# Recommendation forward: embedding lookup, pairwise dot products, three-layer MLP

A Trainium2 kernel in raw Bass, and a series of changes to it. Each change is traced through the code, then its result is given.

The batch is cut into 8 halves of 256 samples, each made of two tiles, and every engine runs its own instruction stream over the halves, with the first half and the last half's MLP placed outside the loops. Most embedding rows are fetched by indirect DMAs from the Pool queue through `index`, while six small tables are looked up by one-hot matmuls against tables split into high and low parts. The tensor engine turns gathered rows into `embT`, forms the dot products in `dots_ps`, and runs the three layers of the previous half in `misc_ps` between them. The scalar and vector engines share the draining of PSUM, and the vector engine also builds the one-hot masks and stages the next half's rows of `ids_sb` into `index`. Counting semaphores such as `index_ready`, `gathered`, `turn_full`, `h1_ready` and `misc_full` order all of it, with thresholds that grow with the half.

## The inputs

The reference program's inputs, by name, type and shape:

~~~text
r_dense_features: float32 [2048, 128]
ids: int32 [2048, 26]
tbl_0: float32 [125000, 128]
tbl_1: float32 [1250, 128]
tbl_2: float32 [1250, 128]
tbl_3: float32 [1250, 128]
tbl_4: float32 [1250, 128]
tbl_5: float32 [12500, 128]
tbl_6: float32 [1000, 128]
tbl_7: float32 [12500, 128]
tbl_8: float32 [1000, 128]
tbl_9: float32 [1250, 128]
tbl_10: float32 [1000, 128]
tbl_11: float32 [1000, 128]
tbl_12: float32 [12500, 128]
tbl_13: float32 [1250, 128]
tbl_14: float32 [12500, 128]
tbl_15: float32 [12500, 128]
tbl_16: float32 [12500, 128]
tbl_17: float32 [1000, 128]
tbl_18: float32 [1250, 128]
tbl_19: float32 [1000, 128]
tbl_20: float32 [12500, 128]
tbl_21: float32 [1000, 128]
tbl_22: float32 [12500, 128]
tbl_23: float32 [1250, 128]
tbl_24: float32 [1250, 128]
tbl_25: float32 [1000, 128]
W_top1: float32 [607, 512]
b_top1: float32 [512]
W_top2: float32 [512, 256]
b_top2: float32 [256]
W_top3: float32 [256, 1]
~~~

## The kernel

This version passes the check below.

~~~python
from contextlib import ExitStack
import concourse.bass as bass
from concourse import mybir
BATCH, TABLES, D = 2048, 26, 128
HALF, TILE, SPG = 256, 128, 4
JT = TILE // SPG
GPH = HALF // SPG
NHALF = BATCH // HALF
SLOTS = TABLES + 1
COLS = TABLES
ROWS = 32
PAIRS = TABLES * (TABLES + 1) // 2
CPAIRS = COLS // 2
MERGED = sum(TABLES - 1 - c for c in range(0, COLS, 2))
REST = MERGED - 128
POS = 128 + 64
FCH = 3
FK = [128, 128, 64 + REST]
H1, H2 = 512, 256
M1, M2 = H1 // 128, H2 // 128
HOT_ROWS = 1000
HOT_CH = 8
HOT_K = HOT_ROWS // HOT_CH
HOT = [6, 8, 10, 11, 17, 19]
EARLY = [21, 25]
GATHERED = [t for t in range(TABLES) if t not in HOT + EARLY] + EARLY
ORDER = GATHERED + HOT
NG, NH, NE = len(GATHERED), len(HOT), len(EARLY)
TGROUPS = [list(range(a, min(a + 4, NG))) for a in range(0, NG, 4)]
GR = len(TGROUPS)
GB = JT // 4
UNITS = 3
HB = (NH + 1) // 2
TURNS = "a" * GR + "avavavav"[:GR]
RAW = 3
BACK, PAIR, LAYER1, LAYER2, LAYER3, USES = 0, 4, 6, 8, 9, 10
DRAINS = "aaaa" "vv" "aa" "a" "v"
def drained_before(i):
    return DRAINS[:i].count("v"), DRAINS[:i].count("a")
def turned_before(u):
    return TURNS[:u].count("v"), TURNS[:u].count("a")
def width(cp):
    return TABLES - 1 - 2 * cp
def first_merged(cp):
    return sum(width(i) for i in range(cp))
def build(nc, ids_tiles, ids_hot, ids_early, dense_t, tables, w1_dense, w1_pairs, b1, w2, b2, w3, y):
    fp32, f32r, i32 = mybir.dt.float32, mybir.dt.float32r, mybir.dt.int32
    ALU, ACT = mybir.AluOpType, mybir.ActivationFunctionType
    ctx = ExitStack()
    with ctx:
        def sb(name, shape, dt=fp32):
            return ctx.enter_context(nc.sbuf_tensor(name, shape, dt))
        def sem(name):
            return ctx.enter_context(nc.semaphore(name))
        ids_sb = sb("ids_sb", [128, 2 * NHALF + 2, TABLES], i32)
        index = sb("index", [128, 2, TABLES], i32)
        ids_cast = sb("ids_cast", [128, NH * HALF], i32)
        ids_cast_early = sb("ids_cast_early", [128, NE * HALF], i32)
        dense = sb("dense", [D, HALF])
        dense_hi, dense_lo = sb("dense_hi", [D, HALF], f32r), sb("dense_lo", [D, HALF], f32r)
        emb = sb("emb", [128, 2, NG * D])
        embT = sb("embT", [D, 2, JT, SPG, ROWS])
        onehot = sb("onehot", [128, UNITS, HOT_CH, HALF], f32r)
        hot_hi = sb("hot_hi", [HOT_K, NH, HOT_CH * D], f32r)
        hot_lo = sb("hot_lo", [HOT_K, NH, HOT_CH * D], f32r)
        row_id = sb("row_id", [128, HOT_CH])
        row_id_i = sb("row_id_i", [128, HOT_CH], i32)
        dots = sb("dots", [128, COLS, GPH])
        pairs_all = sb("pairs_all", [128, HOT_CH * D])
        pairs = pairs_all[:, 0:SPG * POS].rearrange("p (s f) -> p s f", s=SPG)
        pairs_hi, pairs_lo = sb("pairs_hi", [128, FCH, HALF], f32r), sb("pairs_lo", [128, FCH, HALF], f32r)
        w1d_hi, w1d_lo = sb("w1d_hi", [128, H1], f32r), sb("w1d_lo", [128, H1], f32r)
        w1p_hi, w1p_lo = sb("w1p_hi", [128, FCH * H1], f32r), sb("w1p_lo", [128, FCH * H1], f32r)
        w2_hi, w2_lo = sb("w2_hi", [128, M1 * H2], f32r), sb("w2_lo", [128, M1 * H2], f32r)
        w3s = sb("w3s", [128, M2])
        b1s = sb("b1s", [128, M1])
        b2s = sb("b2s", [128, M2])
        h1 = sb("h1", [128, M1 * HALF])
        h1_hi, h1_lo = sb("h1_hi", [128, M1 * HALF], f32r), sb("h1_lo", [128, M1 * HALF], f32r)
        h2 = sb("h2", [128, M2, HALF])
        ys = sb("ys", [128, NHALF * 2])
        ident = sb("ident", [128, 128])
        early_hi = [h1_hi] + [sb(f"early_hi{e}", [HOT_K, HOT_CH * D], f32r) for e in range(1, NE)]
        early_lo = [h1_lo] + [sb(f"early_lo{e}", [HOT_K, HOT_CH * D], f32r) for e in range(1, NE)]
        scrap = sb("scrap", [1, 4])
        raw = [dots[:, :, :].rearrange("p c g -> p (c g)"), pairs_all, h1]
        def bank(name):
            return ctx.enter_context(nc.psum_tensor(name, [128, 512], fp32))
        turn_ps = [bank(f"turn_ps{i}") for i in range(2)]
        hot_ps = [bank(f"hot_ps{i}") for i in range(2)]
        dots_ps = [bank(f"dots_ps{i}") for i in range(2)]
        misc_ps = [bank(f"misc_ps{i}") for i in range(2)]
        s_ids, s_out = sem("s_ids"), sem("s_out")
        s_cast_first = sem("s_cast_first")
        s_index = sem("s_index")
        s_consts = sem("s_consts")
        s_dense = sem("s_dense")
        s_cast = [sem(f"s_cast{i}") for i in range(2)]
        s_raw = [sem(f"s_raw{i}") for i in range(RAW)]
        s_fold = sem("s_fold")
        s_ident, s_rowid, s_rowid_f = sem("s_ident"), sem("s_rowid"), sem("s_rowid_f")
        split_hi, split_lo = sem("split_hi"), sem("split_lo")
        index_ready = [sem(f"index_ready{t}") for t in range(2)]
        gathered = [sem(f"gathered{t}") for t in range(2)]
        turn_full = sem("turn_full")
        turned_v, turned_a = sem("turned_v"), sem("turned_a")
        dense_in = sem("dense_in")
        dense_split_hi, dense_split = sem("dense_split_hi"), sem("dense_split")
        onehot_ready, hot_done = sem("onehot_ready"), sem("hot_done")
        s_cast_early, early_ready, early_done = sem("s_cast_early"), sem("early_ready"), sem("early_done")
        early_in = sem("early_in")
        hot_in = sem("hot_in")
        dots_full = sem("dots_full")
        dots_v, dots_a = sem("dots_v"), sem("dots_a")
        misc_full = sem("misc_full")
        misc_v, misc_a = sem("misc_v"), sem("misc_a")
        pairs_hi_ready = sem("pairs_hi_ready")
        h1_hi_ready, h1_ready = sem("h1_hi_ready"), sem("h1_ready")
        end_full, end_v, end_a, end_hi, end_lo = (sem(f"end_{x}") for x in ("full", "v", "a", "hi", "lo"))
        END_BACK = misc_ps + turn_ps
        END_PAIR, END_LAYER1 = misc_ps, [ps[:, 0:HALF] for ps in hot_ps + dots_ps]
        END_LAYER2, END_LAYER3 = [ps[:, 0:HALF] for ps in turn_ps], misc_ps[0]
        END_H1, END_H2, END_Y = 2, 5, 6
        block = ctx.enter_context(nc.Block())
        def rows(slot, first, count):
            return embT[:, slot, :, :, first:first + count]
        def dots_part(t, b, s):
            at = t * JT + 4 * b
            return dots[32 * s:32 * s + 32, :, at:at + 4]
        def dots_bank(b, s):
            v = dots_ps[b % 2][32 * s:32 * s + 32, :].rearrange("p (g c) -> p c g", g=4)
            return v[:, s * 32:s * 32 + COLS, :]
        jobs = [(n % RAW, HOT_K, HOT_CH * D, hot_hi[:, n, :], hot_lo[:, n, :]) for n in range(NH)]
        jobs += [((NH + e) % RAW, HOT_K, HOT_CH * D, early_hi[e][0:HOT_K, :], early_lo[e][0:HOT_K, :]) for e in range(NE)]
        jobs.append((2, 128, M1 * H2, w2_hi[:, :], w2_lo[:, :]))
        jobs.append((1, 128, 2 * H1, w1p_hi[:, 0:2 * H1], w1p_lo[:, 0:2 * H1]))
        jobs.append((2, FK[2], H1, w1p_hi[0:FK[2], 2 * H1:3 * H1], w1p_lo[0:FK[2], 2 * H1:3 * H1]))
        jobs.append((1, 128, H1, w1d_hi[:, :], w1d_lo[:, :]))
        TJ, NJ, FOLD = NH + NE, len(jobs), len(jobs) - 1
        def staged(eng, j):
            slot, parts, size = jobs[j][:3]
            eng.wait_ge(s_raw[slot], 16 * sum(job[0] == slot for job in jobs[:j + 1]))
            if j == FOLD:
                eng.wait_ge(s_fold, 1)
            return raw[slot][0:parts, 0:size]
        @block.sync
        def _(sp):
            def load_cast(part, half, first=0):
                a, b = (first * HALF, UNITS * HALF) if part == 0 else (UNITS * HALF, NH * HALF)
                src = ids_hot[bass.ds(half, 1), a:b]
                sp.dma_start(ids_cast[:, a:b], bass.AP(src.tensor, src.offset, [[0, 128], [1, b - a]]))\
                  .then_inc(s_cast[part], 16)
            def load_dense(half):
                sp.dma_start(dense[:, :], dense_t[bass.ds(half, 1), :, :].rearrange("a d n -> d (a n)"))\
                  .then_inc(s_dense, 16)
            sources = [tables[t].rearrange("(p c) d -> p (c d)", c=HOT_CH) for t in HOT + EARLY]
            sources.append(w2.rearrange("(a p) n -> p a n", p=128))
            sources.append(w1_pairs[0:256, :].rearrange("(a p) n -> p a n", a=2))
            sources.append(w1_pairs[256:, :])
            sources.append(w1_dense.rearrange("(a p) n -> p a n", a=2))
            def load_job(j):
                slot, parts, size = jobs[j][:3]
                before = [i for i in range(j) if jobs[i][0] == slot]
                if before:
                    sp.wait_ge(split_lo, before[-1] + 1)
                if j == FOLD:
                    size = 2 * H1
                out = raw[slot][0:parts, 0:size]
                if len(sources[j].shape) == 3:
                    out = out.rearrange("p (a n) -> p a n", a=sources[j].shape[1])
                sp.dma_start(out, sources[j]).then_inc(s_raw[slot], 16)
            sp.dma_start(index[:, :, :], ids_tiles[:, 0:2, :]).then_inc(s_index, 16)
            sp.dma_start(ids_cast[:, 0:HALF], bass.AP(ids_hot.tensor, ids_hot.offset, [[0, 128], [1, HALF]]))\
              .then_inc(s_cast_first, 16)
            load_job(0)
            load_cast(0, 0, 1)
            load_job(1)
            load_cast(1, 0)
            load_job(2)
            sp.dma_start(ids_sb[:, 0:2 * NHALF, :], ids_tiles).then_inc(s_ids, 16)
            load_dense(0)
            sp.dma_start(w3s[:, :], w3).then_inc(s_consts, 16)
            sp.dma_start(b1s[:, :], b1).then_inc(s_consts, 16)
            sp.dma_start(b2s[:, :], b2).then_inc(s_consts, 16)
            sp.dma_start(ids_cast_early[:, :], bass.AP(ids_early.tensor, ids_early.offset, [[0, 128], [1, NE * HALF]]))\
              .then_inc(s_cast_early, 16)
            for j in range(3, TJ):
                load_job(j)
                if j == 3:
                    sp.wait_ge(onehot_ready, UNITS)
                    load_cast(0, 1)
            for j in range(TJ, NJ):
                load_job(j)
            with sp.Fori(0, NHALF) as k:
                sp.wait_ge(onehot_ready, NH * (k + 1))
                load_cast(1, k + 1)
                sp.wait_ge(dense_split, k + 1)
                load_dense(k + 1)
                sp.wait_ge(onehot_ready, NH * (k + 1) + UNITS)
                load_cast(0, k + 2)
            sp.wait_ge(end_v, END_Y)
            sp.dma_start(y, ys[:, :]).then_inc(s_out, 16)
            sp.wait_ge(s_out, 16)
            sp.wait_ge(s_cast[0], 16 * (NHALF + 2))
            sp.wait_ge(s_cast[1], 16 * (NHALF + 1))
            sp.wait_ge(s_dense, 16 * (NHALF + 1))
        @block.gpsimd
        def _(pool):
            pool.iota(row_id_i[:, :], [[1, HOT_CH]], base=0, channel_multiplier=HOT_CH).then_inc(s_rowid, 1)
            pool.memset(ident[:, :], 0.0).then_inc(s_ident, 1)
            pool.wait_ge(s_ident, 1)
            pool.affine_select(out=ident[:, :], in_=ident[:, :], compare_op=ALU.not_equal, fill=1.0,
                               base=0, pattern=[[-1, 128]], channel_multiplier=1).then_inc(s_ident, 1)
            def gather(k, t, tables_of_half):
                if tables_of_half is GATHERED:
                    pool.wait_ge(index_ready[t], k)
                else:
                    pool.wait_ge(s_index, 16)
                pool.nop(nofuse=True)
                for n, table in enumerate(tables_of_half):
                    pool.indirect_dma_start(
                        emb[:, t, n * D:(n + 1) * D], None, tables[table],
                        bass.IndirectOffsetOnAxis(index[:, t, table:table + 1], 0)).then_inc(gathered[t], 16)
            for t in range(2):
                gather(0, t, GATHERED[:NG - NE])
            with pool.Fori(1, NHALF) as k:
                for t in range(2):
                    gather(k, t, GATHERED)
        @block.tensor
        def _(pe):
            def hot(k, n, first):
                b = n // 2
                if n % 2 == 0:
                    pe.wait_ge(hot_in, HB * k + b + 1)
                if first:
                    pe.wait_ge(split_lo, n + 1)
                pe.wait_ge(onehot_ready, NH * k + n + 1)
                out = hot_ps[b % 2][:, (n % 2) * HALF:(n % 2 + 1) * HALF]
                look_up(out, hot_hi[:, n, :], hot_lo[:, n, :], n % UNITS).then_inc(hot_done, 1)
            def look_up(out, high, low, unit):
                for c in range(HOT_CH):
                    for part in (high, low):
                        mm = nc.tensor.matmul(out, part[:, c * D:(c + 1) * D], onehot[0:HOT_K, unit, c, :],
                                              start=(c == 0 and part is high),
                                              stop=(c == HOT_CH - 1 and part is low))
                return mm
            def early():
                for e in range(NE):
                    n = NH + e
                    if n % 2 == 0:
                        pe.wait_ge(hot_in, n // 2 + 1)
                    pe.wait_ge(split_lo, n + 1)
                    pe.wait_ge(early_ready, e + 1)
                    look_up(hot_ps[n // 2 % 2][:, HALF * (n % 2):HALF * (n % 2 + 1)], early_hi[e][0:HOT_K, :],
                            early_lo[e][0:HOT_K, :], n % UNITS).then_inc(early_done, 1)
            def turn_drained(k, u):
                done, engine = turned_before(u % (2 * GR) + 1), TURNS[u]
                at, count = ("va".index(engine), TURNS.count(engine))
                pe.wait_ge((turned_v, turned_a)[at], count * (k - 1 if u < 0 else k) + done[at])
            def turn(k, t, first, last, is_first=False):
                if first == 0:
                    pe.wait_ge(gathered[t], 16 * (NG - NE) if is_first else 16 * NG * (k + 1) - 16 * NE)
                for g, group in list(enumerate(TGROUPS))[first:last]:
                    u = t * GR + g
                    if u >= 2 or not is_first:
                        turn_drained(k, u - 2)
                    for m, n in enumerate(group):
                        if is_first and n == NG - NE:
                            break
                        mm = nc.tensor.transpose(turn_ps[u % 2][:, m * 128:(m + 1) * 128],
                                                 emb[:, t, n * D:(n + 1) * D], ident[:, :])
                    mm.then_inc(turn_full, 1)
            def gram(k, t):
                done = turned_before(GR * (t + 1))
                if t == 1:
                    pe.wait_ge(turned_v, TURNS.count("v") * k + done[0])
                pe.wait_ge(turned_a, TURNS.count("a") * k + done[1])
                pe.wait_ge(dense_in, k + 1)
                pe.wait_ge(hot_in, HB * (k + 1) + 2)
                for b in range(GB):
                    u = t * GB + b
                    pe.wait_ge(dots_v, 2 * GB * k + u + 1)
                    pe.wait_ge(dots_a, 2 * GB * k + u + 1)
                    for m in range(4):
                        group = embT[:, t, 4 * b + m, :, :]
                        out = dots_ps[b % 2][:, m * 128:(m + 1) * 128].rearrange("p (s c) -> p s c", s=SPG)
                        mm = nc.tensor.matmul(out[:, :, 0:COLS], group.rearrange("d s r -> d (s r)"),
                                              group[:, :, 0:COLS], start=True, stop=True)
                    mm.then_inc(dots_full, 1)
            def misc_bank(q, i):
                before = (i - 2) % USES
                done = drained_before(before + 1)
                at = 1 if DRAINS[before] == "a" else 0
                n = DRAINS.count(DRAINS[before])
                pe.wait_ge((misc_v, misc_a)[at], n * q + (1 if i < 2 else done[at] + 1))
                return misc_ps[i % 2]
            def misc_drained(q, i):
                done = drained_before(i)
                pe.wait_ge(misc_v, DRAINS.count("v") * q + done[0] + 1)
                pe.wait_ge(misc_a, DRAINS.count("a") * q + done[1] + 1)
            def back(q, i):
                if i == 0:
                    pe.wait_ge(dots_v, 2 * GB * (q + 1) + 2)
                    pe.wait_ge(dots_a, 2 * GB * (q + 1) + 2)
                back_into(misc_bank(q, BACK + i), i).then_inc(misc_full, 1)
            def back_into(ps, i):
                for m, cp in enumerate(range(4 * i, min(4 * i + 4, CPAIRS))):
                    mm = nc.tensor.transpose(ps[:, m * 128:(m + 1) * 128],
                                             dots[:, 2 * cp:2 * cp + 2, :].rearrange("p c g -> p (c g)"), ident[:, :])
                return mm
            def pair(q, i):
                if i == 0:
                    misc_drained(q, PAIR)
                pair_into(misc_bank(q, PAIR + i), i).then_inc(misc_full, 1)
            def pair_into(ps, i):
                if i == 0:
                    for s in range(SPG):
                        mm = nc.tensor.transpose(ps[:, s * 128:(s + 1) * 128], pairs[:, s, 0:128], ident[:, :])
                else:
                    for s in reversed(range(SPG)):
                        nc.tensor.transpose(ps[0:FK[2], s * GPH:(s + 2) * GPH], pairs[:, s, 64:MERGED], ident[:, :])
                    for s in range(SPG):
                        mm = nc.tensor.transpose(ps[0:64, (s + 1) * GPH:(s + 3) * GPH], pairs[:, s, 128:POS], ident[:, :])
                return mm
            def product(out, terms, start=True, stop=True):
                for n, (w, x) in enumerate(terms):
                    mm = nc.tensor.matmul(out, w, x, start=start and n == 0, stop=stop and n == len(terms) - 1)
                return mm
            def three(w_hi, w_lo, x_hi, x_lo):
                return [(w_hi, x_hi), (w_lo, x_hi), (w_hi, x_lo)]
            def terms1(m, f):
                cols = slice(m * 128, (m + 1) * 128)
                if f == 0:
                    return three(w1d_hi[:, cols], w1d_lo[:, cols], dense_hi[:, :], dense_lo[:, :])
                f, n = f - 1, FK[f - 1]
                cols = slice(f * H1 + m * 128, f * H1 + (m + 1) * 128)
                return three(w1p_hi[0:n, cols], w1p_lo[0:n, cols], pairs_hi[0:n, f, :], pairs_lo[0:n, f, :])
            def terms2(m, c):
                cols, x = slice(c * H2 + m * 128, c * H2 + (m + 1) * 128), slice(c * HALF, (c + 1) * HALF)
                return three(w2_hi[:, cols], w2_lo[:, cols], h1_hi[:, x], h1_lo[:, x])
            def layer1(q, m):
                if m == 0:
                    misc_drained(q, LAYER1)
                    pe.wait_ge(split_lo, NJ)
                    pe.wait_ge(dense_split, q + 1)
                i = LAYER1 + m // 2
                ps = misc_bank(q, i) if m % 2 == 0 else misc_ps[i % 2]
                mm = product(ps[:, m % 2 * HALF:(m % 2 + 1) * HALF],
                             [term for f in range(FCH + 1) for term in terms1(m, f)])
                if m % 2:
                    mm.then_inc(misc_full, 1)
            def layer2(q, m, first, last):
                if m == 0:
                    pe.wait_ge(h1_ready, M1 * (q + 1))
                    misc_bank(q, LAYER2)
                mm = product(misc_ps[LAYER2 % 2][:, m * HALF:(m + 1) * HALF],
                             [term for c in range(first, last) for term in terms2(m, c)],
                             start=(first == 0), stop=(last == M1))
                if m == M2 - 1 and last == M1:
                    mm.then_inc(misc_full, 1)
            def layer3(q):
                misc_drained(q, LAYER3)
                final(misc_bank(q, LAYER3)).then_inc(misc_full, 1)
            def final(ps):
                for a in range(2):
                    for c in range(M2):
                        mm = nc.tensor.matmul(ps[:, a:a + 1], h2[:, c, a * 128:(a + 1) * 128], w3s[:, c:c + 1],
                                              start=(c == 0), stop=(c == M2 - 1))
                return mm
            def half(k, first):
                q = None if first else k - 1
                for n in range(4):
                    hot(k, n, first)
                    if not first:
                        back(q, n)
                for n in range(4, NH):
                    hot(k, n, first)
                    if not first and n < 6:
                        pair(q, n - 4)
                for m, groups in enumerate(((0, 2), (2, 4), (4, GR))):
                    turn(k, 0, *groups, first)
                    if not first:
                        layer1(q, m)
                if first:
                    early()
                else:
                    layer1(q, 3)
                if first:
                    pe.wait_ge(early_in, 1)
                gram(k, 0)
                if not first:
                    layer2(q, 0, 0, M1)
                turn(k, 1, 0, 2, first)
                if not first:
                    layer2(q, 1, 0, 2)
                turn(k, 1, 2, 4, first)
                if not first:
                    layer2(q, 1, 2, M1)
                turn(k, 1, 4, GR, first)
                gram(k, 1)
                if not first:
                    layer3(q)
            pe.wait_ge(s_ident, 2)
            half(0, True)
            pe.wait_ge(s_consts, 48)
            with pe.Fori(1, NHALF) as k:
                half(k, False)
            pe.wait_ge(dots_v, 2 * GB * NHALF + 2)
            pe.wait_ge(dots_a, 2 * GB * NHALF + 2)
            misc_drained(NHALF - 1, 0)
            for i, ps in enumerate(END_BACK):
                back_into(ps, i).then_inc(end_full, 1)
            pe.wait_ge(dense_split, NHALF)
            for m in range(M1):
                product(END_LAYER1[m], terms1(m, 0), stop=False)
            pe.wait_ge(end_v, 2)
            pe.wait_ge(end_a, 2)
            for i, ps in enumerate(END_PAIR):
                pair_into(ps, i).then_inc(end_full, 1)
            pe.wait_ge(end_hi, 1)
            for m in range(M1):
                product(END_LAYER1[m], terms1(m, 1)[:2] + terms1(m, 2)[:2], start=False, stop=False)
            pe.wait_ge(end_lo, 2)
            for m in range(M1):
                product(END_LAYER1[m], terms1(m, 3) + terms1(m, 1)[2:] + terms1(m, 2)[2:], start=False)\
                    .then_inc(end_full, 1)
            for c in range(M1):
                for part in range(2):
                    pe.wait_ge((end_hi, end_lo)[part], 2 + c + 1)
                    for m in range(M2):
                        terms = terms2(m, c)[2:] if part else terms2(m, c)[:2]
                        mm = product(END_LAYER2[m], terms, start=(c == 0 and not part), stop=(c == M1 - 1 and part == 1))
                        if c == M1 - 1 and part:
                            mm.then_inc(end_full, 1)
            pe.wait_ge(end_v, END_H2)
            pe.wait_ge(end_a, END_H2)
            final(END_LAYER3).then_inc(end_full, 1)
        def turn_copy(eng, copy, k, t, g, is_first=False):
            u, group = t * GR + g, TGROUPS[g]
            eng.wait_ge(turn_full, 2 * GR * k + u + 1)
            w = len(group) - (NE if is_first and g == GR - 1 else 0)
            v = turn_ps[u % 2][:, 0:w * 128].rearrange("d (f s j) -> d j s f", f=w, s=SPG)
            copy(rows(t, 1 + group[0], w), v).then_inc(turned_v if TURNS[u] == "v" else turned_a, 1)
        def misc_wait(eng, q, i):
            eng.wait_ge(misc_full, USES * q + i + 1)
        def back_out(eng, copy, q, i):
            misc_wait(eng, q, i)
            pairs_from(copy, misc_ps[i % 2], i).then_inc(misc_v if DRAINS[i] == "v" else misc_a, 1)
        def pairs_from(copy, ps, i):
            cps = range(4 * i, min(4 * i + 4, CPAIRS))
            for m, cp in enumerate(cps):
                v = ps[:, m * 128:(m + 1) * 128].rearrange("g (s r) -> g s r", s=SPG)
                at = first_merged(cp)
                copy(pairs[:, :, at:at + width(cp)], v[:, :, 2 * cp + 2:2 * cp + 2 + width(cp)])
            v = ps[0:GPH, 8 * i + 1:8 * i + 2]
            at = MERGED + 4 * i
            v = bass.AP(v.tensor, v.offset, [v.ap[0], [ROWS, SPG], [128 + 2, len(cps)]])
            return copy(pairs[0:GPH, :, at:at + len(cps)], v)
        def pair_bank(i, ps=None):
            ps = ps or misc_ps[(PAIR + i) % 2]
            if i == 0:
                return (ps[:, :].rearrange("p (s f g) -> p f s g", s=SPG, f=2),
                        *(x[:, 0:2, :].rearrange("p f (s g) -> p f s g", s=SPG) for x in (pairs_hi, pairs_lo)))
            return ps[0:FK[2], GPH:GPH + HALF], pairs_hi[0:FK[2], 2, :], pairs_lo[0:FK[2], 2, :]
        @block.scalar
        def _(act):
            def copy(out, in_):
                return nc.scalar.activation(out, in_, ACT.Copy)
            def split(j):
                data = staged(act, j)
                copy(jobs[j][3], data).then_inc(split_hi, 1)
            def hot_out(k, b):
                w = min(2, NH - 2 * b)
                act.wait_ge(hot_done, NH * k + 2 * b + w)
                for t in range(2):
                    v = hot_ps[b % 2][:, 0:w * HALF].rearrange("d (f t j s) -> d t j s f", f=w, t=2, j=JT)
                    out = copy(rows(t, 1 + NG + 2 * b, w), v[:, t])
                out.then_inc(hot_in, 1)
            def early_out():
                act.wait_ge(early_done, NE)
                b, at = NH // 2, HALF * (NH % 2)
                for t in range(2):
                    v = hot_ps[b % 2][:, at:at + NE * HALF].rearrange("d (f t j s) -> d t j s f", f=NE, t=2, j=JT)
                    out = copy(rows(t, 1 + NG - NE, NE), v[:, t])
                out.then_inc(early_in, 1)
            def turn_out(k, t, first, last, is_first=False):
                for g in range(first, last):
                    if TURNS[t * GR + g] == "a":
                        turn_copy(act, copy, k, t, g, is_first)
            def dots_out(k, t, between={}):
                for b in range(GB):
                    if b in between:
                        between[b]()
                    act.wait_ge(dots_full, 2 * GB * k + t * GB + b + 1)
                    for s in (2, 3):
                        out = copy(dots_part(t, b, s), dots_bank(b, s))
                    out.then_inc(dots_a, 1)
            def pair_hi(q, i):
                misc_wait(act, q, PAIR + i)
                ps, high, low = pair_bank(i)
                copy(high, ps).then_inc(pairs_hi_ready, 1)
            def layer1_out(q, i):
                misc_wait(act, q, LAYER1 + i)
                for m in (2 * i, 2 * i + 1):
                    out = nc.scalar.activation(h1[:, m * HALF:(m + 1) * HALF],
                                               misc_ps[(LAYER1 + i) % 2][:, m % 2 * HALF:(m % 2 + 1) * HALF],
                                               ACT.Relu, bias=b1s[:, m:m + 1])
                out.then_inc(misc_a, 1)
            def layer1_hi(q, i):
                act.wait_ge(misc_a, DRAINS.count("a") * q + drained_before(LAYER1 + i + 1)[1] + 1)
                part = slice(2 * i * HALF, (2 * i + 2) * HALF)
                copy(h1_hi[:, part], h1[:, part]).then_inc(h1_hi_ready, 1)
            def layer2_out(q):
                misc_wait(act, q, LAYER2)
                for m in range(M2):
                    out = nc.scalar.activation(h2[:, m, :], misc_ps[LAYER2 % 2][:, m * HALF:(m + 1) * HALF],
                                               ACT.Relu, bias=b2s[:, m:m + 1])
                out.then_inc(misc_a, 1)
            def dense_hi_out(k):
                act.wait_ge(s_dense, 16 * (k + 1))
                copy(dense_hi[:, :], dense[:, :]).then_inc(dense_split_hi, 1)
            def half(k, first):
                q = None if first else k - 1
                for n in range(4):
                    if n % 2:
                        hot_out(k, n // 2)
                    if not first:
                        back_out(act, copy, q, n)
                if not first:
                    pair_hi(q, 0)
                hot_out(k, 2)
                if not first:
                    pair_hi(q, 1)
                if NH > 6:
                    hot_out(k, 3)
                turn_out(k, 0, 0, 4)
                if not first:
                    layer1_out(q, 0)
                turn_out(k, 0, 4, GR, first)
                if first:
                    split(TJ)
                    early_out()
                else:
                    layer1_hi(q, 0)
                    layer1_out(q, 1)
                if first:
                    split(TJ + 1)
                    act.wait_ge(split_lo, TJ)
                dots_out(k, 0, {1: lambda: first or layer1_hi(q, 1), 4: lambda: dense_hi_out(k)})
                turn_out(k, 1, 0, GR, first)
                if first:
                    for j in range(TJ + 2, NJ):
                        split(j)
                if not first:
                    layer2_out(q)
                dots_out(k, 1)
            for j in range(TJ):
                split(j)
            act.wait_ge(s_consts, 48)
            half(0, True)
            with act.Fori(1, NHALF) as k:
                half(k, False)
            def h1_hi_end(m):
                part = slice(m * HALF, (m + 1) * HALF)
                act.wait_ge((end_a, end_v)[m % 2], END_H1 + m // 2 + 1)
                copy(h1_hi[:, part], h1[:, part]).then_inc(end_hi, 1)
            for i in (0, 2):
                act.wait_ge(end_full, i + 1)
                pairs_from(copy, END_BACK[i], i).then_inc(end_a, 1)
            for i in range(2):
                act.wait_ge(end_full, 4 + i + 1)
                ps, high, low = pair_bank(i, END_PAIR[i])
                copy(high, ps).then_inc(end_hi, 1)
            for m in (0, 2):
                act.wait_ge(end_full, 6 + m + 1)
                nc.scalar.activation(h1[:, m * HALF:(m + 1) * HALF], END_LAYER1[m], ACT.Relu, bias=b1s[:, m:m + 1])\
                  .then_inc(end_a, 1)
                h1_hi_end(m)
                h1_hi_end(m + 1)
            act.wait_ge(end_full, 11)
            nc.scalar.activation(h2[:, 0, :], END_LAYER2[0], ACT.Relu, bias=b2s[:, 0:1]).then_inc(end_a, 1)
        @block.vector
        def _(dve):
            def copy(out, in_):
                return nc.vector.tensor_copy(out, in_)
            def rest(out, full, high):
                return nc.vector.tensor_tensor(out, full, high, ALU.subtract)
            def split(j):
                data = staged(dve, j)
                dve.wait_ge(split_hi, j + 1)
                rest(jobs[j][4], data, jobs[j][3]).then_inc(split_lo, 1)
            def stage(t, tile):
                copy(index[:, t, :], ids_sb[:, bass.ds(tile, 1), :].rearrange("p a f -> p (a f)"))\
                    .then_inc(index_ready[t], 1)
            def stage_next(k, t):
                dve.wait_ge(turn_full, 2 * GR * k + GR * (t + 1))
                stage(t, 2 * k + t + 2)
            def one_hot(n, chunks=range(HOT_CH)):
                ids = ids_cast[0:HOT_K, n * HALF:(n + 1) * HALF]
                for c in chunks:
                    out = nc.vector.tensor_scalar(onehot[0:HOT_K, n % UNITS, c, :], ids, row_id[0:HOT_K, c:c + 1], None,
                                                  ALU.is_equal)
                if c == HOT_CH - 1:
                    out.then_inc(onehot_ready, 1)
            def one_hot_early(e):
                dve.wait_ge(s_cast_early, 16)
                dve.wait_ge(hot_done, NH + e - UNITS + 1)
                for c in range(HOT_CH):
                    out = nc.vector.tensor_scalar(onehot[0:HOT_K, (NH + e) % UNITS, c, :],
                                                  ids_cast_early[0:HOT_K, e * HALF:(e + 1) * HALF],
                                                  row_id[0:HOT_K, c:c + 1], None, ALU.is_equal)
                out.then_inc(early_ready, 1)
            def one_hot_again(k, n):
                dve.wait_ge(hot_done, NH * k + n - UNITS + 1)
                one_hot(n)
            def dense_rows(k):
                dve.wait_ge(s_dense, 16 * (k + 1))
                for t in range(2):
                    v = dense[:, :].rearrange("d (s t j) -> d t j s", s=SPG, t=2)
                    out = copy(rows(t, 0, 1).rearrange("d j s r -> d j (s r)"), v[:, t])
                out.then_inc(dense_in, 1)
            def dots_out(k, t, between={}, ahead={}):
                for b in range(GB):
                    if b in between:
                        between[b]()
                    dve.wait_ge(dots_full, 2 * GB * k + t * GB + b + 1)
                    for s in (0, 1):
                        out = copy(dots_part(t, b, s), dots_bank(b, s))
                    out.then_inc(dots_v, 1)
                    if b in ahead:
                        one_hot_ahead(*ahead[b])
            def one_hot_ahead(first, count):
                for i in range(first, first + count):
                    one_hot(i // HOT_CH, [i % HOT_CH])
            def pair_lo(q, i):
                dve.wait_ge(pairs_hi_ready, 2 * q + i + 1)
                ps, high, low = pair_bank(i)
                rest(low, ps, high).then_inc(misc_v, 1)
            def h1_lo_out(q, i):
                dve.wait_ge(h1_hi_ready, 2 * q + i // 2 + 1)
                part = slice(i * HALF, (i + 1) * HALF)
                rest(h1_lo[:, part], h1[:, part], h1_hi[:, part]).then_inc(h1_ready, 1)
            def dense_lo_out(k):
                dve.wait_ge(dense_split_hi, k + 1)
                rest(dense_lo[:, :], dense[:, :], dense_hi[:, :]).then_inc(dense_split, 1)
            def result(q):
                misc_wait(dve, q, LAYER3)
                copy(ys[:, bass.ds(2 * q, 2)], misc_ps[LAYER3 % 2][:, 0:2]).then_inc(misc_v, 1)
            def half(k, first):
                q = None if first else k - 1
                dense_rows(k)
                for n in range(UNITS, NH):
                    if first:
                        split(n)
                    one_hot_again(k, n)
                if first:
                    for e in range(NE):
                        split(NH + e)
                        one_hot_early(e)
                    split(TJ)
                if not first:
                    pair_lo(q, 0)
                    pair_lo(q, 1)
                stage_next(k, 0)
                if not first:
                    for i in range(2):
                        h1_lo_out(q, i)
                dve.wait_ge(s_cast[0], 16 * (k + 2))
                dve.wait_ge(hot_done, NH * (k + 1))
                if first:
                    split(TJ + 1)
                    dve.wait_ge(early_done, NE)
                dots_out(k, 0, {} if first else {2: lambda: h1_lo_out(q, 2), 3: lambda: h1_lo_out(q, 3)},
                         {b: (b - 4, 1) for b in range(4, GB)})
                for g in range(GR):
                    if TURNS[GR + g] == "v":
                        turn_copy(dve, copy, k, 1, g)
                        if g == 1:
                            one_hot_ahead(4, 4)
                            dense_lo_out(k)
                stage_next(k, 1)
                if first:
                    for j in range(TJ + 2, NJ):
                        if j == FOLD:
                            dve.wait_ge(s_raw[jobs[j][0]], 16 * sum(job[0] == jobs[j][0] for job in jobs))
                            v = raw[jobs[j][0]]
                            nc.vector.tensor_tensor(v[:, 0:H1], v[:, 0:H1], v[:, H1:2 * H1], ALU.add).then_inc(s_fold, 1)
                        split(j)
                    dve.wait_ge(split_lo, NJ)
                    nc.vector.memset(pairs[:, :, MERGED + CPAIRS:POS], 0.0)
                dots_out(k, 1, {}, {b: (8 + 2 * b, 2) for b in range(GB)})
                if not first:
                    result(q)
            nc.vector.memset(rows(0, SLOTS, ROWS - SLOTS), 0.0).then_inc(hot_in, 1)
            nc.vector.memset(rows(1, SLOTS, ROWS - SLOTS), 0.0).then_inc(hot_in, 1)
            nc.vector.memset(ids_sb[:, 2 * NHALF:, :], 0).then_inc(dots_v, 2)
            nc.vector.memset(scrap[:, 0:1], 0.0).then_inc(dots_a, 2)
            nc.vector.memset(scrap[:, 1:2], 0.0).then_inc(misc_v, 1)
            nc.vector.memset(scrap[:, 2:3], 0.0).then_inc(misc_a, 1)
            dve.wait_ge(s_rowid, 1)
            copy(row_id[:, :], row_id_i[:, :]).then_inc(s_rowid_f, 1)
            dve.wait_ge(s_rowid_f, 1)
            for n in range(UNITS):
                dve.wait_ge(s_cast_first if n == 0 else s_cast[0], 16)
                one_hot(n)
                split(n)
            dve.wait_ge(s_ids, 16)
            dve.wait_ge(s_cast[1], 16)
            half(0, True)
            with dve.Fori(1, NHALF) as k:
                dve.wait_ge(s_cast[1], 16 * (k + 1))
                half(k, False)
            def h1_lo_end(m):
                part = slice(m * HALF, (m + 1) * HALF)
                dve.wait_ge(end_hi, 2 + m + 1)
                rest(h1_lo[:, part], h1[:, part], h1_hi[:, part]).then_inc(end_lo, 1)
            def relu(out, ps, bias):
                return nc.vector.tensor_scalar(out, ps, bias, 0.0, ALU.add, ALU.max)
            for i in (1, 3):
                dve.wait_ge(end_full, i + 1)
                pairs_from(copy, END_BACK[i], i).then_inc(end_v, 1)
            for i in range(2):
                dve.wait_ge(end_hi, i + 1)
                ps, high, low = pair_bank(i, END_PAIR[i])
                rest(low, ps, high).then_inc(end_lo, 1)
            for m in (1, 3):
                dve.wait_ge(end_full, 6 + m + 1)
                relu(h1[:, m * HALF:(m + 1) * HALF], END_LAYER1[m], b1s[:, m:m + 1]).then_inc(end_v, 1)
                h1_lo_end(m - 1)
                h1_lo_end(m)
            dve.wait_ge(end_full, 12)
            relu(h2[:, 1, :], END_LAYER2[1], b2s[:, 1:2]).then_inc(end_v, 1)
            dve.wait_ge(end_full, 13)
            copy(ys[:, 2 * (NHALF - 1):], END_LAYER3[:, 0:2]).then_inc(end_v, 1)
def kernel(**inputs):
    import numpy as _np
    import concourse.bacc as _bacc
    from concourse import mybir as _mybir
    from concourse.bass_utils import run_bass_kernel_spmd as _run
    a = {name: _np.asarray(v) for name, v in inputs.items()}
    w1 = a["W_top1"]
    def weight_rows(found):
        rows = []
        for c, r in found:
            if c == 0:
                rows.append(D + ORDER[r - 1])
            else:
                f, g = sorted((ORDER[c - 1], ORDER[r - 1]))
                rows.append(D + TABLES + f * (TABLES - 1) - f * (f - 1) // 2 + g - f - 1)
        return w1[rows]
    even, odd = ([(c + side, r) for c in range(0, COLS, 2) for r in range(c + 2, SLOTS)] for side in (0, 1))
    even += [(c, c + 1) for c in range(0, COLS, 2)]
    w1_pairs = [weight_rows(even[:128]), weight_rows(odd[:128]), weight_rows(even[128:]),
                _np.zeros((POS - len(even), H1), w1.dtype), weight_rows(odd[128:])]
    ids = a["ids"].reshape(NHALF // 2, SPG, 2, 2, JT, TABLES)
    ids_tiles = ids.transpose(1, 4, 0, 2, 3, 5).reshape(TILE, 2 * NHALF, TABLES)
    ids_hot = ids[..., HOT].transpose(0, 2, 5, 3, 4, 1).reshape(NHALF, NH * HALF)
    dense = a["r_dense_features"].reshape(NHALF // 2, SPG, 2, GPH, D).transpose(0, 2, 4, 1, 3).reshape(NHALF, D, HALF)
    arrays = {
        "ids_tiles": ids_tiles,
        "ids_hot": _np.concatenate([ids_hot, ids_hot[:2]]),
        "ids_early": ids[0][..., EARLY][:, 0].transpose(3, 1, 2, 0).reshape(NE * HALF),
        "dense_t": _np.concatenate([dense, dense[:1]]),
        "w1_dense": _np.concatenate([w1[:D], w1[-D:]]),
        "w1_pairs": _np.concatenate(w1_pairs),
        "b1": a["b_top1"].reshape(-1, 128).T,
        "w2": a["W_top2"],
        "b2": a["b_top2"].reshape(-1, 128).T,
        "w3": a["W_top3"].reshape(-1, 128).T,
    }
    arrays.update({f"tbl_{t}": a[f"tbl_{t}"] for t in range(TABLES)})
    nc = _bacc.Bacc("TRN2", target_bir_lowering=False, num_devices=1)
    h = {}
    for name in arrays:
        arrays[name] = _np.ascontiguousarray(arrays[name])
        h[name] = nc.dram_tensor(name, arrays[name].shape, _mybir.dt.from_np(arrays[name].dtype), kind="ExternalInput").ap()
    y = nc.dram_tensor("y", (128, NHALF * 2), _mybir.dt.float32, kind="ExternalOutput").ap()
    build(nc, h["ids_tiles"], h["ids_hot"], h["ids_early"], h["dense_t"], [h[f"tbl_{t}"] for t in range(TABLES)], h["w1_dense"],
          h["w1_pairs"], h["b1"], h["w2"], h["b2"], h["w3"], y)
    r = _run(nc, [arrays], core_ids=[0])
    out = r.results[0]["y"].reshape(2, GPH, NHALF // 2, 2, 2)
    return _np.ascontiguousarray(out.transpose(2, 4, 0, 3, 1)).reshape(BATCH, 1)
~~~

## The check

Each version is built for the chip and then run in the instruction-level simulator with its race detector on. The run must end, and the outputs must be finite and agree with the reference within bounds. A version can fail by a data race (a PSUM bank conflict among them), a semaphore race, a deadlock, NaN or inf, wrong values, a read of memory that it has not written, or a refusal by the build. The simulator fills memory that was never written with NaN and refuses most reads of bytes that still belong to an earlier tile.

## Change 1, to the kernel above

~~~diff
--- before.py
+++ after.py
@@ -91,7 +91,6 @@
         dots_ps = [bank(f"dots_ps{i}") for i in range(2)]
         misc_ps = [bank(f"misc_ps{i}") for i in range(2)]
         s_ids, s_out = sem("s_ids"), sem("s_out")
-        s_cast_first = sem("s_cast_first")
         s_index = sem("s_index")
         s_consts = sem("s_consts")
         s_dense = sem("s_dense")
@@ -145,8 +144,9 @@
             return raw[slot][0:parts, 0:size]
         @block.sync
         def _(sp):
-            def load_cast(part, half, first=0):
-                a, b = (first * HALF, UNITS * HALF) if part == 0 else (UNITS * HALF, NH * HALF)
+            def load_cast(part, half, a=None, b=None):
+                if a is None:
+                    a, b = (0, UNITS * HALF) if part == 0 else (UNITS * HALF, NH * HALF)
                 src = ids_hot[bass.ds(half, 1), a:b]
                 sp.dma_start(ids_cast[:, a:b], bass.AP(src.tensor, src.offset, [[0, 128], [1, b - a]]))\
                   .then_inc(s_cast[part], 16)
@@ -170,10 +170,9 @@
                     out = out.rearrange("p (a n) -> p a n", a=sources[j].shape[1])
                 sp.dma_start(out, sources[j]).then_inc(s_raw[slot], 16)
             sp.dma_start(index[:, :, :], ids_tiles[:, 0:2, :]).then_inc(s_index, 16)
-            sp.dma_start(ids_cast[:, 0:HALF], bass.AP(ids_hot.tensor, ids_hot.offset, [[0, 128], [1, HALF]]))\
-              .then_inc(s_cast_first, 16)
+            load_cast(0, 0, 0, HALF)
             load_job(0)
-            load_cast(0, 0, 1)
+            load_cast(0, 0, HALF, UNITS * HALF)
             load_job(1)
             load_cast(1, 0)
             load_job(2)
@@ -201,7 +200,7 @@
             sp.wait_ge(end_v, END_Y)
             sp.dma_start(y, ys[:, :]).then_inc(s_out, 16)
             sp.wait_ge(s_out, 16)
-            sp.wait_ge(s_cast[0], 16 * (NHALF + 2))
+            sp.wait_ge(s_cast[0], 16 * (NHALF + 3))
             sp.wait_ge(s_cast[1], 16 * (NHALF + 1))
             sp.wait_ge(s_dense, 16 * (NHALF + 1))
         @block.gpsimd
@@ -665,7 +664,7 @@
                 if not first:
                     for i in range(2):
                         h1_lo_out(q, i)
-                dve.wait_ge(s_cast[0], 16 * (k + 2))
+                dve.wait_ge(s_cast[0], 16 * (k + 3))
                 dve.wait_ge(hot_done, NH * (k + 1))
                 if first:
                     split(TJ + 1)
@@ -701,7 +700,7 @@
             copy(row_id[:, :], row_id_i[:, :]).then_inc(s_rowid_f, 1)
             dve.wait_ge(s_rowid_f, 1)
             for n in range(UNITS):
-                dve.wait_ge(s_cast_first if n == 0 else s_cast[0], 16)
+                dve.wait_ge(s_cast[0], 16 if n == 0 else 32)
                 one_hot(n)
                 split(n)
             dve.wait_ge(s_ids, 16)
~~~

The change removes `s_cast_first`, issues both opening pieces of `ids_cast` through `load_cast` on `s_cast[0]`, and raises the later waits on that semaphore by 16. Two things are to be checked: whether the raised thresholds on `s_cast[0]` match the number of loads issued by each wait, and whether `s_cast[0]` at 16 means that the first piece of `ids_cast` has landed in full.

The loads on `s_cast[0]` are the two opening pieces, `load_cast(0, 1)`, and one `load_cast(0, k + 2)` in each of 8 trips: 11, which is `NHALF + 3`. Half `k` waits for `16 * (k + 3)`, 48 at `k` = 0, covering everything through half `k + 1`. The next load needs `onehot_ready` at `NH * (k + 1) + UNITS`, raised only after that wait. `load_cast(0, 1)` likewise needs `onehot_ready` at `UNITS`, so 32 in the prologue takes both pieces in full. These counts agree.

The remaining wait is 16, before `one_hot(0)`. Between the two pieces the sync engine issues only `load_job(0)`, whose `before` list is empty, so both pieces are in flight together. Each spans 128 partitions over 16 engines, and the Trainium skill's page "DMA: Bandwidth & Descriptors" says that each engine posts its own +1. Eight engines done with both pieces give 16 while the other eight still owe columns `0:HALF`. `one_hot(0)` can then compare ids that have not landed.

Verdict: it fails with a semaphore race.

Result: the version failed with a semaphore race.

~~~text
SemaphoreRace: DVE (I-1677) waits for semaphore $105 s_cast0 >= 16, which can be met by SP (I-53) (incremented it to 16) and also by SP (I-55) (incremented it to 32): on hardware the wait may pass after either.
~~~

## Change 2, to the kernel above

~~~diff
--- before.py
+++ after.py
@@ -91,8 +91,6 @@
         dots_ps = [bank(f"dots_ps{i}") for i in range(2)]
         misc_ps = [bank(f"misc_ps{i}") for i in range(2)]
         s_ids, s_out = sem("s_ids"), sem("s_out")
-        s_cast_first = sem("s_cast_first")
-        s_index = sem("s_index")
         s_consts = sem("s_consts")
         s_dense = sem("s_dense")
         s_cast = [sem(f"s_cast{i}") for i in range(2)]
@@ -145,8 +143,8 @@
             return raw[slot][0:parts, 0:size]
         @block.sync
         def _(sp):
-            def load_cast(part, half, first=0):
-                a, b = (first * HALF, UNITS * HALF) if part == 0 else (UNITS * HALF, NH * HALF)
+            def load_cast(part, half):
+                a, b = (0, UNITS * HALF) if part == 0 else (UNITS * HALF, NH * HALF)
                 src = ids_hot[bass.ds(half, 1), a:b]
                 sp.dma_start(ids_cast[:, a:b], bass.AP(src.tensor, src.offset, [[0, 128], [1, b - a]]))\
                   .then_inc(s_cast[part], 16)
@@ -169,15 +167,12 @@
                 if len(sources[j].shape) == 3:
                     out = out.rearrange("p (a n) -> p a n", a=sources[j].shape[1])
                 sp.dma_start(out, sources[j]).then_inc(s_raw[slot], 16)
-            sp.dma_start(index[:, :, :], ids_tiles[:, 0:2, :]).then_inc(s_index, 16)
-            sp.dma_start(ids_cast[:, 0:HALF], bass.AP(ids_hot.tensor, ids_hot.offset, [[0, 128], [1, HALF]]))\
-              .then_inc(s_cast_first, 16)
+            sp.dma_start(ids_sb[:, 0:2 * NHALF, :], ids_tiles).then_inc(s_ids, 16)
+            load_cast(0, 0)
             load_job(0)
-            load_cast(0, 0, 1)
             load_job(1)
             load_cast(1, 0)
             load_job(2)
-            sp.dma_start(ids_sb[:, 0:2 * NHALF, :], ids_tiles).then_inc(s_ids, 16)
             load_dense(0)
             sp.dma_start(w3s[:, :], w3).then_inc(s_consts, 16)
             sp.dma_start(b1s[:, :], b1).then_inc(s_consts, 16)
@@ -212,10 +207,7 @@
             pool.affine_select(out=ident[:, :], in_=ident[:, :], compare_op=ALU.not_equal, fill=1.0,
                                base=0, pattern=[[-1, 128]], channel_multiplier=1).then_inc(s_ident, 1)
             def gather(k, t, tables_of_half):
-                if tables_of_half is GATHERED:
-                    pool.wait_ge(index_ready[t], k)
-                else:
-                    pool.wait_ge(s_index, 16)
+                pool.wait_ge(index_ready[t], k + 1)
                 pool.nop(nofuse=True)
                 for n, table in enumerate(tables_of_half):
                     pool.indirect_dma_start(
@@ -388,15 +380,15 @@
                 if first:
                     pe.wait_ge(early_in, 1)
                 gram(k, 0)
+                turn(k, 1, 0, 2, first)
                 if not first:
                     layer2(q, 0, 0, M1)
-                turn(k, 1, 0, 2, first)
-                if not first:
-                    layer2(q, 1, 0, 2)
                 turn(k, 1, 2, 4, first)
                 if not first:
-                    layer2(q, 1, 2, M1)
+                    layer2(q, 1, 0, 1)
                 turn(k, 1, 4, GR, first)
+                if not first:
+                    layer2(q, 1, 1, M1)
                 gram(k, 1)
                 if not first:
                     layer3(q)
@@ -697,14 +689,16 @@
             nc.vector.memset(scrap[:, 0:1], 0.0).then_inc(dots_a, 2)
             nc.vector.memset(scrap[:, 1:2], 0.0).then_inc(misc_v, 1)
             nc.vector.memset(scrap[:, 2:3], 0.0).then_inc(misc_a, 1)
+            dve.wait_ge(s_ids, 16)
+            for t in range(2):
+                stage(t, t)
             dve.wait_ge(s_rowid, 1)
             copy(row_id[:, :], row_id_i[:, :]).then_inc(s_rowid_f, 1)
             dve.wait_ge(s_rowid_f, 1)
+            dve.wait_ge(s_cast[0], 16)
             for n in range(UNITS):
-                dve.wait_ge(s_cast_first if n == 0 else s_cast[0], 16)
                 one_hot(n)
                 split(n)
-            dve.wait_ge(s_ids, 16)
             dve.wait_ge(s_cast[1], 16)
             half(0, True)
             with dve.Fori(1, NHALF) as k:
~~~

The change loads `ids_sb` first, fills `index` for half 0 through `stage`, drops `s_index` and `s_cast_first`, loads the first `ids_cast` part whole, and reorders `layer2` among the `turn` calls. Two things are to be checked: whether `index_ready[t]` at `k + 1` means that `index` holds half `k`'s rows, and whether the reordered `layer2` pieces keep their accumulation in `misc_ps` and their waits satisfiable.

`stage(t, t)` follows `dve.wait_ge(s_ids, 16)`, and one load alone increments `s_ids`, so `ids_sb` has landed. It raises `index_ready[t]` to 1 with half 0's rows. `stage_next(k, t)` copies tile `2 * k + t + 2`, half `k + 1`, and raises it to `k + 2`, the value `gather(k + 1, ...)` awaits. Its overwrite waits for `turn_full`, and `turn` waits for `gathered[t]` at 288, then 320 more per half, so every read is over. `s_cast[0]` has one opening load, which suits `16 * (k + 2)`.

All `layer2` pieces write `misc_ps[0]`, and only transposes into `turn_ps` stand between them. Columns 0:256 finish 12 matmuls before 256:512 take 3 with a start and 9 without, so the bank-wide clearing of written-bits touches no open sum.

`h1_ready` at `4 * (q + 1)` needs `h1_lo_out`, run before or inside `dots_out(k, 0)`, which `gram(k, 0)` feeds earlier. Turn groups 7, 8, 9 need copies of 5, 6, 7, none of which awaits layer 2. `layer2_out` follows `turn_out` on the scalar engine, matching the new order, so no circle forms.

Verdict: it passes the check.

Result: the version passed the check.

## Change 3, to the kernel above

~~~diff
--- before.py
+++ after.py
@@ -145,8 +145,9 @@
             return raw[slot][0:parts, 0:size]
         @block.sync
         def _(sp):
-            def load_cast(part, half, first=0):
-                a, b = (first * HALF, UNITS * HALF) if part == 0 else (UNITS * HALF, NH * HALF)
+            def load_cast(part, half, a=None, b=None):
+                if a is None:
+                    a, b = (0, UNITS * HALF) if part == 0 else (UNITS * HALF, NH * HALF)
                 src = ids_hot[bass.ds(half, 1), a:b]
                 sp.dma_start(ids_cast[:, a:b], bass.AP(src.tensor, src.offset, [[0, 128], [1, b - a]]))\
                   .then_inc(s_cast[part], 16)
@@ -170,10 +171,9 @@
                     out = out.rearrange("p (a n) -> p a n", a=sources[j].shape[1])
                 sp.dma_start(out, sources[j]).then_inc(s_raw[slot], 16)
             sp.dma_start(index[:, :, :], ids_tiles[:, 0:2, :]).then_inc(s_index, 16)
-            sp.dma_start(ids_cast[:, 0:HALF], bass.AP(ids_hot.tensor, ids_hot.offset, [[0, 128], [1, HALF]]))\
-              .then_inc(s_cast_first, 16)
+            load_cast(0, 0, 0, HALF)
             load_job(0)
-            load_cast(0, 0, 1)
+            load_cast(0, 0, HALF, UNITS * HALF)
             load_job(1)
             load_cast(1, 0)
             load_job(2)
@@ -201,7 +201,7 @@
             sp.wait_ge(end_v, END_Y)
             sp.dma_start(y, ys[:, :]).then_inc(s_out, 16)
             sp.wait_ge(s_out, 16)
-            sp.wait_ge(s_cast[0], 16 * (NHALF + 2))
+            sp.wait_ge(s_cast[0], 16 * (NHALF + 3))
             sp.wait_ge(s_cast[1], 16 * (NHALF + 1))
             sp.wait_ge(s_dense, 16 * (NHALF + 1))
         @block.gpsimd
@@ -665,7 +665,7 @@
                 if not first:
                     for i in range(2):
                         h1_lo_out(q, i)
-                dve.wait_ge(s_cast[0], 16 * (k + 2))
+                dve.wait_ge(s_cast[0], 16 * (k + 3))
                 dve.wait_ge(hot_done, NH * (k + 1))
                 if first:
                     split(TJ + 1)
@@ -701,7 +701,7 @@
             copy(row_id[:, :], row_id_i[:, :]).then_inc(s_rowid_f, 1)
             dve.wait_ge(s_rowid_f, 1)
             for n in range(UNITS):
-                dve.wait_ge(s_cast_first if n == 0 else s_cast[0], 16)
+                dve.wait_ge(s_cast[0], 16 if n == 0 else 32)
                 one_hot(n)
                 split(n)
             dve.wait_ge(s_ids, 16)
~~~

The change keeps `s_cast_first` allocated but issues both opening `ids_cast` loads on `s_cast[0]` through `load_cast`, with the prologue waiting for 16 and then 32 and later thresholds raised by 16. Two things are to be checked: whether the `one_hot(0)` wait on `s_cast[0]` can be met only by the load of the columns it reads, and whether the `k + 3` and `NHALF + 3` thresholds equal the loads issued.

`one_hot(0)` reads columns 0 to 255 of `ids_cast` on 125 partitions, after `dve.wait_ge(s_cast[0], 16 if n == 0 else 32)`. The first piece writes those columns, the second writes 256 to 767, and both add 16 to `s_cast[0]`; `s_cast_first` is neither raised nor awaited. Only `load_job(0)` lies between them, with an empty `before`, so the sync engine issues the second without waiting for the first.

Each piece runs on 16 engines that finish independently, and the Trainium skill's DMA page warns that a later DMA's early increments can fill an earlier one's count on a shared semaphore. Fifteen engines done with the first piece plus one of them done with the second make 16, while the sixteenth still owes its 8 partitions. The wait passes with part of the columns not landed.

The other thresholds match the loads: 2 + 1 + 8 = 11 is `NHALF + 3`, and `16 * (k + 3)` at `k` = 0 is the two pieces plus `load_cast(0, 1)`. The wait for 16 alone does not identify its load.

Verdict: it fails with a semaphore race.

Result: the version failed with a semaphore race.

~~~text
SemaphoreRace: DVE (I-1677) waits for semaphore $106 s_cast0 >= 16, which can be met by SP (I-53) (incremented it to 16) and also by SP (I-55) (incremented it to 32): on hardware the wait may pass after either.
~~~
